# Attention phase: projection groups reordered and the next head's first four score tiles moved in among them, on three engines

A Trainium2 kernel in raw Bass, reviewed for correctness before it was run.

## The reference

~~~python
import numpy as np
import jax
import jax.numpy as jnp
def _softmax(x, axis=-1):
    return jax.nn.softmax(x, axis=axis)
def _gelu(x):
    return jax.nn.gelu(x, approximate=True)
def _silu(x):
    return jax.nn.silu(x)
def _sigmoid(x):
    return jax.nn.sigmoid(x)
def _layernorm(x, axis=-1, eps=1e-05):
    m = jnp.mean(x, axis=axis, keepdims=True)
    v = jnp.var(x, axis=axis, keepdims=True)
    return (x - m) / jnp.sqrt(v + eps)
def _scatter_add(tgt, idx, src, axis=0):
    return tgt.at[idx].add(src)
def _segment_sum(src, seg, n):
    return jax.ops.segment_sum(src, seg, n)
kernel_name = 'mk_prb_d1_jaxref_r4_01b11c'
def setup_inputs(seed: int=0):
    np.random.seed(seed)
    _w = jnp.asarray
    def _L0_attn_setup():
        import jax, jax.numpy as jnp
        import numpy as np
        B, S, HID = (1, 512, 512)
        H, NOPE, ROPE, VDIM = (16, 128, 64, 128)
        QR, KVR = (384, 128)
        IH, ID = (16, 128)
        TOPK = 128
        THETA = 10000.0
        EPS = 1e-06
        SCALE = (NOPE + ROPE) ** (-0.5)
        NEG = -1000000000.0
        def _cos_sin(s, dim, dtype):
            inv = 1.0 / THETA ** (np.arange(0, dim, 2, dtype=np.float32) / dim)
            t = np.arange(s, dtype=np.float32)
            f = np.outer(t, inv)
            emb = np.concatenate([f, f], -1)
            return (jnp.asarray(np.cos(emb), dtype), jnp.asarray(np.sin(emb), dtype))
        def _rope(x, cos, sin):
            x1, x2 = jnp.split(x, 2, axis=-1)
            rot = jnp.concatenate([-x2, x1], axis=-1)
            return x * cos[None, :, None, :] + rot * sin[None, :, None, :]
        def _rmsnorm(x, w):
            v = jnp.mean(x.astype(jnp.float32) ** 2, -1, keepdims=True)
            return (x.astype(jnp.float32) * jax.lax.rsqrt(v + EPS)).astype(x.dtype) * w
        def _layernorm(x, w, b):
            m = jnp.mean(x, -1, keepdims=True)
            v = jnp.var(x, -1, keepdims=True)
            return (x - m) * jax.lax.rsqrt(v + EPS) * w + b
        key = jax.random.key(seed)
        ks = jax.random.split(key, 12)
        g = lambda k, shp: jax.random.normal(k, shp, jnp.float32) * 0.02
        return {'hidden_states': jax.random.normal(ks[0], (B, S, HID), jnp.float32), 'q_a_w': g(ks[1], (QR, HID)), 'q_a_ln_w': jnp.ones((QR,), jnp.float32), 'q_b_w': g(ks[2], (H * (NOPE + ROPE), QR)), 'kv_a_w': g(ks[3], (KVR + ROPE, HID)), 'kv_a_ln_w': jnp.ones((KVR,), jnp.float32), 'kv_b_w': g(ks[4], (H * (NOPE + VDIM), KVR)), 'o_w': g(ks[5], (HID, H * VDIM)), 'idx_wq_b_w': g(ks[6], (IH * ID, QR)), 'idx_wk_w': g(ks[7], (ID, HID)), 'idx_kn_w': jnp.ones((ID,), jnp.float32), 'idx_kn_b': jnp.zeros((ID,), jnp.float32), 'idx_wproj_w': g(ks[8], (IH, HID))}
    _L0_attn_in = _L0_attn_setup()
    def _L0_ffn_setup():
        import jax, jax.numpy as jnp
        import numpy as np
        E = 8
        TOP_K = 2
        D = 512
        M = 1792
        B, S = (2, 512)
        key = jax.random.key(seed)
        kx, kg, k1, k2, k3 = jax.random.split(key, 5)
        x = jax.random.normal(kx, (B, S, D), dtype=jnp.float32)
        gate_w = jax.random.normal(kg, (D, E), dtype=jnp.float32) / np.sqrt(D)
        w1 = jax.random.normal(k1, (E, D, M), dtype=jnp.float32) / np.sqrt(D)
        w2 = jax.random.normal(k2, (E, M, D), dtype=jnp.float32) / np.sqrt(M)
        w3 = jax.random.normal(k3, (E, D, M), dtype=jnp.float32) / np.sqrt(D)
        return {'x': x, 'gate_w': gate_w, 'w1': w1, 'w2': w2, 'w3': w3}
    _L0_ffn_in = _L0_ffn_setup()
    _d = {'L0_attn_hidden_states': _L0_attn_in['hidden_states'], 'L0_attn_q_a_w': _L0_attn_in['q_a_w'], 'L0_attn_q_a_ln_w': _L0_attn_in['q_a_ln_w'], 'L0_attn_q_b_w': _L0_attn_in['q_b_w'], 'L0_attn_kv_a_w': _L0_attn_in['kv_a_w'], 'L0_attn_kv_a_ln_w': _L0_attn_in['kv_a_ln_w'], 'L0_attn_kv_b_w': _L0_attn_in['kv_b_w'], 'L0_attn_o_w': _L0_attn_in['o_w'], 'L0_attn_idx_wq_b_w': _L0_attn_in['idx_wq_b_w'], 'L0_attn_idx_wk_w': _L0_attn_in['idx_wk_w'], 'L0_attn_idx_kn_w': _L0_attn_in['idx_kn_w'], 'L0_attn_idx_kn_b': _L0_attn_in['idx_kn_b'], 'L0_attn_idx_wproj_w': _L0_attn_in['idx_wproj_w'], 'L0_ffn_gate_w': _L0_ffn_in['gate_w'], 'L0_ffn_w1': _L0_ffn_in['w1'], 'L0_ffn_w2': _L0_ffn_in['w2'], 'L0_ffn_w3': _L0_ffn_in['w3']}
    _x0 = _d['L0_attn_hidden_states']
    _d['L0_attn_hidden_states'] = jax.random.normal(jax.random.fold_in(jax.random.key(seed), 1), (2, 1024, 512), dtype=_x0.dtype)
    del _x0
    return _d
def reference(L0_attn_hidden_states, L0_attn_q_a_w, L0_attn_q_a_ln_w, L0_attn_q_b_w, L0_attn_kv_a_w, L0_attn_kv_a_ln_w, L0_attn_kv_b_w, L0_attn_o_w, L0_attn_idx_wq_b_w, L0_attn_idx_wk_w, L0_attn_idx_kn_w, L0_attn_idx_kn_b, L0_attn_idx_wproj_w, L0_ffn_gate_w, L0_ffn_w1, L0_ffn_w2, L0_ffn_w3):
    def _L0_attn_ref(hidden_states, q_a_w, q_a_ln_w, q_b_w, kv_a_w, kv_a_ln_w, kv_b_w, o_w, idx_wq_b_w, idx_wk_w, idx_kn_w, idx_kn_b, idx_wproj_w):
        import jax, jax.numpy as jnp
        import numpy as np
        B, S, HID = (1, 512, 512)
        H, NOPE, ROPE, VDIM = (16, 128, 64, 128)
        QR, KVR = (384, 128)
        IH, ID = (16, 128)
        TOPK = 128
        THETA = 10000.0
        EPS = 1e-06
        SCALE = (NOPE + ROPE) ** (-0.5)
        NEG = -1000000000.0
        def _cos_sin(s, dim, dtype):
            inv = 1.0 / THETA ** (np.arange(0, dim, 2, dtype=np.float32) / dim)
            t = np.arange(s, dtype=np.float32)
            f = np.outer(t, inv)
            emb = np.concatenate([f, f], -1)
            return (jnp.asarray(np.cos(emb), dtype), jnp.asarray(np.sin(emb), dtype))
        def _rope(x, cos, sin):
            x1, x2 = jnp.split(x, 2, axis=-1)
            rot = jnp.concatenate([-x2, x1], axis=-1)
            return x * cos[None, :, None, :] + rot * sin[None, :, None, :]
        def _rmsnorm(x, w):
            v = jnp.mean(x.astype(jnp.float32) ** 2, -1, keepdims=True)
            return (x.astype(jnp.float32) * jax.lax.rsqrt(v + EPS)).astype(x.dtype) * w
        def _layernorm(x, w, b):
            m = jnp.mean(x, -1, keepdims=True)
            v = jnp.var(x, -1, keepdims=True)
            return (x - m) * jax.lax.rsqrt(v + EPS) * w + b
        b, s, _ = hidden_states.shape
        cos, sin = _cos_sin(s, ROPE, hidden_states.dtype)
        qr = _rmsnorm(hidden_states @ q_a_w.T, q_a_ln_w)
        q = (qr @ q_b_w.T).reshape(b, s, H, NOPE + ROPE)
        q_nope, q_pe = (q[..., :NOPE], q[..., NOPE:])
        q_pe = _rope(q_pe, cos, sin)
        ckv = hidden_states @ kv_a_w.T
        c_kv, k_pe = (ckv[..., :KVR], ckv[..., KVR:])
        k_pe = _rope(k_pe[:, :, None, :], cos, sin)
        kv = (_rmsnorm(c_kv, kv_a_ln_w) @ kv_b_w.T).reshape(b, s, H, NOPE + VDIM)
        k_nope, v = (kv[..., :NOPE], kv[..., NOPE:])
        iq = (qr @ idx_wq_b_w.T).reshape(b, s, IH, ID)
        iq = jnp.concatenate([_rope(iq[..., :ROPE], cos, sin), iq[..., ROPE:]], -1)
        ik = _layernorm(hidden_states @ idx_wk_w.T, idx_kn_w, idx_kn_b)
        ik_pe = _rope(ik[:, :, None, :ROPE], cos, sin)[:, :, 0, :]
        ik = jnp.concatenate([ik_pe, ik[..., ROPE:]], -1)
        iw = hidden_states @ idx_wproj_w.T * IH ** (-0.5)
        idx_scores = jnp.einsum('bqh,bhqk->bqk', iw, jax.nn.relu(jnp.einsum('bqhd,bkd->bhqk', iq, ik)))
        causal = jnp.tril(jnp.ones((s, s), bool))
        idx_scores = jnp.where(causal[None], idx_scores, -jnp.inf)
        _, top_idx = jax.lax.top_k(idx_scores, TOPK)
        bi = jnp.arange(b)[:, None, None]
        qi = jnp.arange(s)[None, :, None]
        keep = jnp.zeros((b, s, s), bool).at[bi, qi, top_idx].set(True)
        allowed = keep & causal[None]
        qh = jnp.concatenate([q_nope, q_pe], -1)
        kh = jnp.concatenate([k_nope, jnp.broadcast_to(k_pe, (b, s, H, ROPE))], -1)
        scores = jnp.einsum('bqhd,bkhd->bhqk', qh, kh) * SCALE
        scores = jnp.where(allowed[:, None], scores, NEG)
        attn = jax.nn.softmax(scores, -1)
        out = jnp.einsum('bhqk,bkhd->bqhd', attn, v).reshape(b, s, H * VDIM)
        return out @ o_w.T
    def _L0_ffn_ref(x, gate_w, w1, w2, w3):
        import jax, jax.numpy as jnp
        import numpy as np
        E = 8
        TOP_K = 2
        D = 512
        M = 1792
        B, S = (2, 512)
        b, s, d = x.shape
        x_flat = x.reshape(-1, d)
        router_logits = x_flat @ gate_w
        router_probs = jax.nn.softmax(router_logits, axis=-1)
        topk_w, topk_idx = jax.lax.top_k(router_probs, TOP_K)
        topk_w = topk_w / jnp.sum(topk_w, axis=-1, keepdims=True)
        idx_flat = topk_idx.reshape(-1)
        sort_idx = jnp.argsort(idx_flat)
        x_rep_sort = jnp.take(x_flat, sort_idx // TOP_K, axis=0)
        group_sizes = jnp.bincount(idx_flat, length=E).astype(jnp.int32)
        h = jax.lax.ragged_dot(x_rep_sort, w1, group_sizes)
        h = jax.nn.silu(h) * jax.lax.ragged_dot(x_rep_sort, w3, group_sizes)
        out_sort = jax.lax.ragged_dot(h, w2, group_sizes)
        inv_sort_idx = jnp.argsort(sort_idx)
        out_rep = jnp.take(out_sort, inv_sort_idx, axis=0).reshape(-1, TOP_K, d)
        out = jnp.einsum('tkd,tk->td', out_rep, topk_w)
        return out.reshape(b, s, d)
    x = L0_attn_hidden_states
    xn = _layernorm(x, axis=-1)
    x = x + _L0_attn_ref(xn, L0_attn_q_a_w, L0_attn_q_a_ln_w, L0_attn_q_b_w, L0_attn_kv_a_w, L0_attn_kv_a_ln_w, L0_attn_kv_b_w, L0_attn_o_w, L0_attn_idx_wq_b_w, L0_attn_idx_wk_w, L0_attn_idx_kn_w, L0_attn_idx_kn_b, L0_attn_idx_wproj_w) + _L0_ffn_ref(xn, L0_ffn_gate_w, L0_ffn_w1, L0_ffn_w2, L0_ffn_w3)
    return x
_drawn_inputs = setup_inputs
def setup_inputs(seed=0):
    import zlib
    import numpy as np
    out = dict(_drawn_inputs(seed))
    spreads = {'L0_attn_q_a_ln_w': (1.0, 0.6),
     'L0_attn_kv_a_ln_w': (1.0, 0.6),
     'L0_attn_idx_kn_w': (1.0, 0.6),
     'L0_attn_idx_kn_b': (0.0, 0.8)}
    factors = {'L0_attn_q_a_w': 3.689,
     'L0_attn_q_b_w': 8.0,
     'L0_attn_idx_wq_b_w': 3.75,
     'L0_attn_idx_wk_w': 3.749,
     'L0_attn_idx_wproj_w': 3.76}
    for name, (base, spread) in spreads.items():
        noise = np.random.default_rng([zlib.crc32(name.encode()), seed]).standard_normal(out[name].shape)
        drawn = base * np.exp(spread * noise) if base else spread * noise
        out[name] = jnp.asarray(drawn.astype(out[name].dtype))
    for name, factor in factors.items():
        out[name] = (out[name] * factor).astype(out[name].dtype)
    return out
~~~

## The kernel before

This version passed the check below.

Parts that the change does not touch are left out, as marked.

~~~python
import numpy as np
import concourse.bass as bass
from concourse import mybir
from contextlib import ExitStack
F32 = mybir.dt.float32
F32R = mybir.dt.float32r
I32 = mybir.dt.int32
U32 = mybir.dt.uint32
ALU = mybir.AluOpType
ACT = mybir.ActivationFunctionType
AX = mybir.AxisListType
P = 128
B, S, D = 2, 1024, 512
T = B * S
NT = S // P
KD = D // P
H, NOPE, ROPE, VD = 16, 128, 64, 128
QR, KVR = 384, 128
KQ = QR // P
ID = 128
TOPK = 128
HALF = ROPE // 2
SCALE = float(NOPE + ROPE) ** -0.5
EPS_LN, EPS_RMS = 1e-5, 1e-6
NE, MF = 8, 1792
KM = MF // P
CQ, CKV, CKP, CIK, CIW, CLG = 0, 384, 512, 576, 704, 720
NA = 728
NB = NA - QR
BLK = 256
NBLK = (2 * T - NE) // BLK + NE
ROWS = NBLK * BLK
MASKED = -1.0e30
TAKEN = -3.0e38
EXT = [(i + 1) * P for i in range(NT)]
OFF = [sum(EXT[:i]) for i in range(NT + 1)]
PAIRS = H // 2
NWR = 7
SLAB = 206 * 1024
RT_SHIFTED, RT_MARKED = 1, 14
ROUNDS = TOPK // 8
NPE, NPR, NT0, NT1 = 2, 6, 4, 8
START = NPE + NPR
PER_PAIR = NPE + 2 * (NPR + NT0 + NT1)
FIRST_TILES, LAST_TILES = (1, 2, 3, 4, 5), (6, 7)
def first_group(b, hp, u):
    return b * PAIRS * PER_PAIR + START + hp * PER_PAIR + u * (NT0 + NPR + NT1)
def split_group(b, hp, u, o):
    each = PER_PAIR - NPE
    behind_rotary = u and o >= NT0 + NPE and not (isinstance(hp, int) and hp == PAIRS - 1)
    return b * PAIRS * each + NPR + hp * each + (u * (NT0 + NPR + NT1) + o - (NPE if behind_rotary else 0))
class Ev:
    def __init__(self, sem, credit=0, step=1):
        self.sem, self.credit, self.step = sem, credit, step
    def at(self, n, back=0):
        return (n - (back - 1 - self.credit)) * self.step
def build(nc, io):
    ctx = ExitStack()
    with ctx:
        evs = {"act": [], "dve": [], "pool": [], "pe": [], "sp": []}
        def ev(name, owner, credit=0, step=1):
            e = Ev(ctx.enter_context(nc.semaphore(name)), credit, step)
# ... lines 63 to 67 left out
        ctx.enter_context(nc.sbuf_tensor("slab", [P, SLAB // 4], F32))
# ... lines 69 to 99 left out
        BATCH = cursor[0]
# ... lines 101 to 105 left out
        REGION = cursor[0]
# ... lines 107 to 172 left out
        PT = pair("PT", [P, 2, 512])
# ... lines 174 to 196 left out
        fin = place("fin", [P, 2, D])
        def projection(c, u, part):
            if c < 4:
                return (qn if c < 2 else kT)[part][:, c % 2 * 512:c % 2 * 512 + 512]
            return v_[part][:, u, (c - 4) * 4:(c - 4) * 4 + 4, :]
        banks = ctx.enter_context(nc.psum_tensor("banks", [P, 8, 512]))
        xn_d = nc.dram_tensor("xn_d", (B * NT, P, D), F32, kind="Internal").ap()
        oT_d = nc.dram_tensor("oT_d", (B, H, P, S), F32, kind="Internal").ap()
        part_d = nc.dram_tensor("part_d", (B * NT, P, D), F32, kind="Internal").ap()
        kept_d = [nc.dram_tensor(f"kept_d{i}", (B, P, n), F32R, kind="Internal").ap() for i, n in enumerate((KQ * S, S, 2 * S) * 2)]
        xs_d = nc.dram_tensor("xs_d", (ROWS, D), F32, kind="Internal").ap()
        ys_d = nc.dram_tensor("ys_d", (ROWS, D), F32, kind="Internal").ap()
# ... lines 209 to 214 left out
        phase_end = ctx.enter_context(nc.semaphore("phase_end"))
# ... lines 216 to 339 left out
        def scores_psum(r, width):
            return banks[:, 2 * r:2 * r + 2, :].rearrange("p a c -> p (a c)")[:, 0:width]
        def plain(part):
            return part.bitcast(F32)
        @block.sync
        def _(sp):
# ... lines 346 to 350 left out
            for b in range(B):
# ... lines 352 to 365 left out
                for part, there in zip(kept, kept_d):
                    sp.dma_start(plain(there[b]), plain(part)).then_inc(kept_out.sem, kept_out.step)
                with sp.Fori(0, PAIRS - 1) as hp:
                    for u in range(2):
# ... lines 370 to 438 left out
        def _(act):
# ... lines 440 to 444 left out
            for b in range(B):
# ... lines 446 to 484 left out
                def index_step(hp, u, last):
                    q = b * H + hp * 2 + u
                    for i in range(1, NT):
# ... lines 488 to 491 left out
                        act.activation(relu[:, r, 0:EXT[i]], scores_psum(r, EXT[i]), ACT.Relu).then_inc(relu_ok.sem, relu_ok.step)
                        if i in (2, 4) and not (last and u == 1):
                            queries_hi(q + 1, 1 - u, i // 4)
                    if not last:
                        act.wait_ge(wi_in[u].sem, wi_in[u].at(b * PAIRS + hp + 1))
                        act.activation(wi[0][:, u], wi_raw[:, u], ACT.Copy).then_inc(wi_hi_ok.sem, wi_hi_ok.step)
# ... lines 498 to 510 left out
                barrier(act, 2 * b + 1)
            for b in range(B):
                def pair_weights_hi(p):
                    act.wait_ge(wp_in.sem, wp_in.at(b * PAIRS + p))
                    act.activation(wp[0][:], wp_raw[:], ACT.Copy).then_inc(wp_hi_ok.sem, wp_hi_ok.step)
                def head_weights_hi(h):
                    act.wait_ge(wh_in.sem, wh_in.at(b * H + h))
                    act.activation(wh[0][:], wh_raw[:], ACT.Copy).then_inc(wh_hi_ok.sem, wh_hi_ok.step)
                def rotary_hi(p):
                    for c in range(NPE):
                        act.wait_ge(py_ok.sem, py_ok.at((b * PAIRS + p) * 2 + c))
                        act.activation(qp[0][:, c * 512:c * 512 + 512], py[:, c, :], ACT.Copy).then_inc(qphi_ok.sem, qphi_ok.step)
                def projections_hi(g, o, u):
                    for c in range(NPR):
                        dst, src = projection(c, u, 0), banks[:, 4 + (o + c) % 2, :]
                        if c >= 4:
                            src = src.rearrange("p (t d) -> p t d", t=4)
                        act.wait_ge(sh_full.sem, sh_full.at(g + o + c))
                        act.activation(dst, src, ACT.Copy).then_inc(sh_hi.sem, sh_hi.step)
                def exponentials(h, i):
                    act.wait_ge(masked.sem, masked.at((b * H + h) * NT + i))
                    a = probs[:, OFF[i]:OFF[i + 1]]
                    act.activation(a, a, ACT.Exp, bias=nmax[:, i:i + 1], scale=-1.0,
                                            accum_out=row_sum[:, i:i + 1]).then_inc(exps.sem, exps.step)
                def head_step(hp, u, last):
                    h, g, tail = hp * 2 + u, first_group(b, hp, u), last and u == 1
                    def block_hi(s, kt):
                        jj = 4 * s + kt
                        o = kt if s == 0 else NT0 + (0 if tail else NPR + NPE * u) + kt
                        lo = max(0, kt - 4 * s) * P
                        act.wait_ge(sh_full.sem, sh_full.at(g + o))
                        act.wait_ge(pv_done.sem, pv_done.at((b * H + h) * (NT0 + NT1) + jj, 2))
                        act.activation(PT[0][:, jj % 2, lo:512], banks[:, 4 + o % 2, lo:512], ACT.Copy).then_inc(sh_hi.sem, sh_hi.step)
                    def out_rows(s):
                        act.wait_ge(pv_done.sem, pv_done.at((b * H + h) * (NT0 + NT1) + NT0 + NT1 * s - 1))
                        act.wait_ge(oT_out[s].sem, oT_out[s].at(b * H + h, 1))
                        act.activation(oT[:, s, :], banks[:, 6 + s, :], ACT.Copy).then_inc(oT_read.sem, oT_read.step)
                    if not tail:
                        if u == 1:
                            pair_weights_hi(hp + 1)
                        head_weights_hi(h + 1)
                    block_hi(0, 0)
                    exponentials(h, 4)
                    block_hi(0, 1)
                    exponentials(h, 5)
                    block_hi(0, 2)
                    exponentials(h, 6)
                    block_hi(0, 3)
                    out_rows(0)
                    exponentials(h, 7)
                    if not tail:
                        if u == 1:
                            rotary_hi(hp + 1)
                        projections_hi(g, NT0 + NPE * u, 1 - u)
                    for kt in range(NT1):
                        block_hi(1, kt)
                        if 1 <= kt <= 4 and not tail:
                            exponentials(h + 1, kt - 1)
                    out_rows(1)
                pair_weights_hi(0)
                head_weights_hi(0)
                rotary_hi(0)
                projections_hi(b * PAIRS * PER_PAIR, NPE, 0)
                for i in range(4):
                    exponentials(0, i)
                with act.Fori(0, PAIRS - 1) as hp:
                    for u in range(2):
                        head_step(hp, u, False)
                for u in range(2):
                    head_step(PAIRS - 1, u, True)
                barrier(act, 4 + 2 * b)
                with act.Fori(0, H // 2) as hp:
                    for j in range(2):
                        n = b * H + hp * 2 + j
                        act.wait_ge(o_in[j].sem, o_in[j].at(b * (H // 2) + hp))
                        act.wait_ge(o_mm.sem, o_mm.at(n, 2))
                        act.activation(oTr[0][:, j, :], oT_raw[:, j, :], ACT.Copy).then_inc(ohi_ok.sem, ohi_ok.step)
# ... lines 588 to 633 left out
        def _(dve):
# ... lines 635 to 647 left out
            NTT = B * NT
# ... lines 649 to 734 left out
            for b in range(B):
                if b == 1:
                    begin_best(0)
                with dve.Fori(0, NT // 2) as it:
                    for j in range(2):
# ... lines 740 to 751 left out
                        dve.tensor_scalar(xn[:, j, :], x_sb[:, j, :], ln_mv[:, j, 0:1], ln_r[:, j, 0:1],
                                                     ALU.subtract, ALU.mult).then_inc(normed.sem, normed.step)
                    for j in range(2):
                        n = b * NT + it * 2 + j
                        if b == 1:
                            find_and_take(0, it * 2, LAST_TILES if j else FIRST_TILES)
                        dve.wait_ge(xhi_ok.sem, xhi_ok.at(n))
                        dve.tensor_tensor(xT[1][:, j, :], banks[:, j, :], plain(xT[0][:, j, :]), ALU.subtract).then_inc(xlo_ok.sem, xlo_ok.step)
                    for j in range(2):
                        n = b * NT + it * 2 + j
# ... lines 762 to 778 left out
                        dve.tensor_scalar(nat_q[:, j, 0:QR], banks[:, 2 + 2 * j, 0:QR], r3[:, j, 0:1], None, ALU.mult)
                        dve.tensor_scalar(nat_q[:, j, QR:], bs[:, j, 0:KVR], r3[:, j, 1:2], None, ALU.mult).then_inc(natq_ok.sem, natq_ok.step)
                    for j in range(2):
                        n = b * NT + it * 2 + j
# ... lines 783 to 789 left out
                        dve.tensor_tensor(kpT[1][:, :, cols], banks[:, 7, 0:2 * P].rearrange("p (a c) -> p a c", a=2),
                                          plain(kpT[0][:, :, cols]), ALU.subtract)
                        dve.tensor_tensor(ikT[1][:, cols], banks[:, 7, 2 * P:3 * P], plain(ikT[0][:, cols]), ALU.subtract).then_inc(nlo_ok.sem, nlo_ok.step)
                barrier(dve, 2 * b)
                acc = scores_of[b]
# ... lines 795 to 807 left out
                def index_step(hp, u, last):
                    h = hp * 2 + u
                    q = b * H + h
                    for i in range(1, NT):
                        if i in (1, 4) and not (last and u == 1):
                            queries(q + 1, i // 4)
                        n = q * (NT - 1) + i - 1
# ... lines 815 to 818 left out
                    if b == 1:
                        find_and_take(0, hp + ROUNDS // 2, LAST_TILES if u else FIRST_TILES)
                if b == B - 1:
                    route_start()
# ... lines 823 to 834 left out
            for b in range(B):
# ... lines 836 to 838 left out
                def rotary(g, o, p, c):
                    n, tok = (b * PAIRS + p) * 2 + c, slice(c * 512, c * 512 + 512)
                    bank = 4 + (o + c) % 2
                    dve.wait_ge(sh_full.sem, sh_full.at(g + o + c))
                    dve.wait_ge(py_ok.sem, py_ok.at(n, 1))
                    dve.tensor_tensor(p_scaled[:], banks[:, bank, :], rope_c[:, tok], ALU.mult)
                    dve.tensor_tensor(p_turned[0:64, :], banks[64:128, bank, :], rope_s[64:128, tok], ALU.mult)
                    dve.tensor_tensor(p_turned[64:128, :], banks[0:64, bank, :], rope_s[0:64, tok], ALU.mult).then_inc(sh_read.sem, sh_read.step)
                    dve.wait_ge(sh_read.sem, sh_read.at(g + o + c))
                    dve.wait_ge(qplo_ok.sem, qplo_ok.at(n, 2))
                    dve.tensor_tensor(py[:, c, :], p_scaled[:], p_turned[:], ALU.add).then_inc(py_ok.sem, py_ok.step)
                def rotary_lo(p, c):
                    tok = slice(c * 512, c * 512 + 512)
                    dve.wait_ge(qphi_ok.sem, qphi_ok.at((b * PAIRS + p) * 2 + c))
                    dve.tensor_tensor(qp[1][:, tok], py[:, c, :], plain(qp[0][:, tok]), ALU.subtract).then_inc(qplo_ok.sem, qplo_ok.step)
                def projections_lo(k, o, u, c):
                    dst, src, hi = projection(c, u, 1), banks[:, 4 + (o + c) % 2, :], projection(c, u, 0)
                    if c >= 4:
                        src = src.rearrange("p (t d) -> p t d", t=4)
                    dve.wait_ge(sh_hi.sem, sh_hi.at(k))
                    dve.tensor_tensor(dst, src, plain(hi), ALU.subtract).then_inc(sh_read.sem, sh_read.step)
                def mask_and_max(h, i):
                    behind = in_register(dve, sc_full.at((b * H + h) * NT + i))
                    dve.wait_ge(sc_full.sem, sc_full.step)
                    dve.wait_ge(sc_full.sem, behind)
                    dve.tensor_tensor_reduce(probs[:, OFF[i]:OFF[i + 1]], scores_psum(i % 2, EXT[i]),
                                                        acc[:, OFF[i]:OFF[i + 1]], -SCALE, 3.0e38, ALU.add, ALU.min,
                                                        nmax[:, i:i + 1]).then_inc(masked.sem, masked.step)
                def invert(h, i):
                    dve.wait_ge(exps.sem, exps.at((b * H + h) * NT + i))
                    dve.reciprocal(rinv[:, i:i + 1], row_sum[:, i:i + 1]).then_inc(sums_inv.sem, sums_inv.step)
                def head_step(hp, u, last):
                    h, g, tail = hp * 2 + u, first_group(b, hp, u), last and u == 1
                    def block_lo(s, kt):
                        jj = 4 * s + kt
                        o = kt if s == 0 else NT0 + (0 if tail else NPR + NPE * u) + kt
                        lo = max(0, kt - 4 * s) * P
                        dve.wait_ge(sh_hi.sem, sh_hi.at(split_group(b, hp, u, o)))
                        dve.tensor_tensor(PT[1][:, jj % 2, lo:512], banks[:, 4 + o % 2, lo:512],
                                                      plain(PT[0][:, jj % 2, lo:512]), ALU.subtract).then_inc(sh_read.sem, sh_read.step)
                    def best(*pieces):
                        if b == 0:
                            for what, i in pieces:
                                what(1, h, i)
                    mask_and_max(h, 4)
                    block_lo(0, 0)
                    best((find, 1), (find, 2), (take, 1))
                    mask_and_max(h, 5)
                    invert(h, 4)
                    block_lo(0, 1)
                    best((find, 3), (take, 2))
                    mask_and_max(h, 6)
                    invert(h, 5)
                    block_lo(0, 2)
                    best((find, 4), (take, 3))
                    block_lo(0, 3)
                    invert(h, 6)
                    mask_and_max(h, 7)
                    best((find, 5), (take, 4))
                    if u == 1 and not tail:
                        rotary(g, NT0, hp + 1, 0)
                    invert(h, 7)
                    if not tail:
                        o = NT0 + NPE * u
                        if u == 1:
                            rotary(g, NT0, hp + 1, 1)
                        for c in range(NPR):
                            projections_lo(split_group(b, hp, u, o + c), o, 1 - u, c)
                            if u == 1 and c < NPE:
                                rotary_lo(hp + 1, c)
                    best((find, 6))
                    for kt in range(NT1):
                        block_lo(1, kt)
                        if kt < 4 and not tail:
                            mask_and_max(h + 1, kt)
                        if 1 <= kt <= 4 and not tail:
                            invert(h + 1, kt - 1)
                        if kt == 1:
                            best((take, 5))
                        if kt == 3:
                            best((find, 7))
                        if kt == 5:
                            best((take, 6))
                    best((take, 7))
                for c in range(NPE):
                    rotary(b * PAIRS * PER_PAIR, 0, 0, c)
                for c in range(NPR):
                    projections_lo(b * PAIRS * (PER_PAIR - NPE) + c, NPE, 0, c)
                    if c < NPE:
                        rotary_lo(0, c)
                for i in range(4):
                    mask_and_max(0, i)
                    if i:
                        invert(0, i - 1)
                invert(0, 3)
                with dve.Fori(0, PAIRS - 1) as hp:
                    for u in range(2):
                        head_step(hp, u, False)
                for u in range(2):
                    head_step(PAIRS - 1, u, True)
                if b == 0:
                    end_best(1)
                barrier(dve, 4 + 2 * b)
                with dve.Fori(0, H // 2) as hp:
                    for j in range(2):
                        n = b * H + hp * 2 + j
                        dve.wait_ge(ohi_ok.sem, ohi_ok.at(n))
                        dve.tensor_tensor(oTr[1][:, j, :], oT_raw[:, j, :], plain(oTr[0][:, j, :]), ALU.subtract).then_inc(olo_ok.sem, olo_ok.step)
                dve.wait_ge(o_mm.sem, o_mm.at(b * H + H - 1))
                with dve.Fori(0, NT // 2) as it:
# ... lines 949 to 953 left out
            def up_lo(c, r, q):
                dve.wait_ge(wguhi_ok.sem, wguhi_ok.at(c))
                dve.tensor_tensor(wgu[1][:, q, :], we[:, r, 0:2 * D], plain(wgu[0][:, q, :]), ALU.subtract).then_inc(wgulo_ok.sem, wgulo_ok.step)
            up_lo(0, 0, 0)
            up_lo(1, 1, 1)
            with dve.Fori(0, NBLK) as k:
                for a in range(2):
                    dve.wait_ge(xehi_ok.sem, xehi_ok.at(k * 2 + a))
                    dve.tensor_tensor(xeT[1][:, :, a * P:a * P + P], banks[:, a, :].rearrange("p (k t) -> p k t", k=KD),
                                                  plain(xeT[0][:, :, a * P:a * P + P]), ALU.subtract).then_inc(xelo_ok.sem, xelo_ok.step)
                for m in range(KM):
                    c, q = k * KM + m, m % 2
# ... lines 966 to 968 left out
                    dve.wait_ge(hhi_ok.sem, hhi_ok.at(c))
                    dve.tensor_tensor(hT[1][:, q, :], hf[:, q, :], plain(hT[0][:, q, :]), ALU.subtract).then_inc(hlo_ok.sem, hlo_ok.step)
                    up_lo(c + 2, (m + 2) % NWR, q)
            barrier(dve, 8)
# ... lines 973 to 982 left out
        def _(pool):
# ... lines 984 to 991 left out
            for b in range(B):
                pool.memset(nat_k[:], 0.0).then_inc(nat_clear.sem, nat_clear.step)
                pool.wait_ge(nat_clear.sem, nat_clear.at(b))
                pool.wait_ge(wa_hi_ok.sem, wa_hi_ok.at(b))
                pool.tensor_tensor(wa[1][:], wa_raw[:], plain(wa[0][:]), ALU.subtract).then_inc(wa_lo_ok.sem, wa_lo_ok.step)
                with pool.Fori(0, NT // 2) as it:
                    for j in range(2):
# ... lines 999 to 1012 left out
                        pool.tensor_scalar(ikn[:], bs[:, j, CIK - QR:CIW - QR], ik_mv[:, j, 0:1], r3[:, j, 2:3],
                                                           ALU.subtract, ALU.mult).then_inc(key_step[0].sem, key_step[0].step)
                        pool.tensor_tensor(rk1[:], kp, cos, ALU.mult)
                        pool.tensor_tensor(rk2[:], kp, sin, ALU.mult).then_inc(key_step[1].sem, key_step[1].step)
# ... lines 1017 to 1037 left out
                def weights_lo(q, u):
                    pool.wait_ge(wi_hi_ok.sem, wi_hi_ok.at(q))
                    pool.tensor_tensor(wi[1][:, u], wi_raw[:, u], plain(wi[0][:, u]), ALU.subtract).then_inc(wi_lo_ok.sem, wi_lo_ok.step)
                def queries_lo(q, u):
                    for c in range(2):
                        tok = slice(c * 512, c * 512 + 512)
                        pool.wait_ge(iqhi_ok.sem, iqhi_ok.at(q * 2 + c))
                        pool.tensor_tensor(iqT[1][:, u, tok], iy[:, c, :], plain(iqT[0][:, u, tok]), ALU.subtract).then_inc(iqlo_ok.sem, iqlo_ok.step)
                for u in range(2):
                    weights_lo(b * H + u, u)
# ... lines 1048 to 1062 left out
            for b in range(B):
                def pair_weights_lo(p):
                    pool.wait_ge(wp_hi_ok.sem, wp_hi_ok.at(b * PAIRS + p))
                    pool.tensor_tensor(wp[1][:], wp_raw[:], plain(wp[0][:]), ALU.subtract).then_inc(wp_lo_ok.sem, wp_lo_ok.step)
                def head_weights_lo(h):
                    pool.wait_ge(wh_hi_ok.sem, wh_hi_ok.at(b * H + h))
                    pool.tensor_tensor(wh[1][:], wh_raw[:], plain(wh[0][:]), ALU.subtract).then_inc(wh_lo_ok.sem, wh_lo_ok.step)
                def normalise(h, i):
                    a = probs[:, OFF[i]:OFF[i + 1]]
                    behind = in_register(pool, sums_inv.at((b * H + h) * NT + i))
                    pool.wait_ge(sums_inv.sem, sums_inv.step)
                    pool.wait_ge(sums_inv.sem, behind)
                    pool.tensor_scalar(a, a, rinv[:, i:i + 1], None, ALU.mult).then_inc(p_norm.sem, p_norm.step)
                def head_step(hp, u, last):
                    h, tail = hp * 2 + u, last and u == 1
# ... lines 1078 to 1083 left out
                    if b == 0:
# ... lines 1085 to 1091 left out
                        for k in range(2):
                            pool.indirect_dma_start(xs_d, bass.IndirectOffsetOnAxis(ap=slot_now[:, u, k:k + 1], axis=0),
                                                                  rows[:, u, :], None).then_inc(row_sc[u].sem, row_sc[u].step)
                    if not tail:
                        for i in range(4):
# ... lines 1097 to 1113 left out
                with pool.Fori(0, H // 2) as hp:
                    for j in range(2):
                        n = b * H + hp * 2 + j
                        pool.wait_ge(owhi_ok.sem, owhi_ok.at(n))
                        pool.tensor_tensor(ow[1][:, j, :], ow_raw[:, j, :], plain(ow[0][:, j, :]), ALU.subtract).then_inc(owlo_ok.sem, owlo_ok.step)
                pool.wait_ge(kept_in.sem, kept_in.at(B * len(kept) - 1))
                barrier(pool, 5 + 2 * b)
            pool.wait_ge(wdnhi_ok.sem, wdnhi_ok.at(0))
            pool.tensor_tensor(wdn[1][:, 0, :], we[:, 0, 2 * D:], plain(wdn[0][:, 0, :]), ALU.subtract).then_inc(wdnlo_ok.sem, wdnlo_ok.step)
            with pool.Fori(0, NBLK) as k:
                for m in range(KM):
                    c, q = k * KM + m, m % 2
                    pool.wait_ge(wdnhi_ok.sem, wdnhi_ok.at(c + 1))
                    pool.tensor_tensor(wdn[1][:, 1 - q, :], we[:, (m + 1) % NWR, 2 * D:], plain(wdn[0][:, 1 - q, :]), ALU.subtract).then_inc(wdnlo_ok.sem, wdnlo_ok.step)
            barrier(pool, 8)
            for n in range(B * NT):
# ... lines 1130 to 1136 left out
        def _(pe):
# ... lines 1138 to 1141 left out
            for b in range(B):
# ... lines 1143 to 1171 left out
                def queries(q, u, c):
# ... lines 1173 to 1176 left out
                    for k in range(KQ):
                        last = three(pe, banks[:, 4 + c, :], cut(wi, slice(None), u, k), cut(qrT, slice(None), k, tok), k == 0, k == KQ - 1)
                    last.then_inc(iq_full.sem, iq_full.step)
                def index_step(hp, u, last_pair):
                    q = b * H + hp * 2 + u
                    for i in range(1, NT):
                        if i in (1, 4):
                            if not (last_pair and u == 1):
                                queries(q + 1, 1 - u, i // 4)
                            pe.wait_ge(iqlo_ok.sem, iqlo_ok.at(q * 2 + i // 4))
# ... lines 1187 to 1189 left out
                        for lo in range(0, EXT[i], 512):
                            hi = min(EXT[i], lo + 512)
                            last = three(pe, banks[:, 2 * r + lo // 512, 0:hi - lo], cut(iqT, slice(None), u, slice(i * P, i * P + P)),
                                         cut(ikT, slice(None), slice(lo, hi)))
                        last.then_inc(is_full.sem, is_full.step)
                for c in range(2):
# ... lines 1196 to 1206 left out
                barrier(pe, 2 * b + 1)
            for b in range(B):
                def turn(g, o):
                    pe.wait_ge(sh_read.sem, sh_read.at(g + o, 2))
                    return banks[:, 4 + o % 2, :]
                def rotary(g, o, p):
                    pe.wait_ge(wp_lo_ok.sem, wp_lo_ok.at(b * PAIRS + p))
                    for c in range(NPE):
                        out = turn(g, o + c)
                        for k in range(KQ):
                            last = three(pe, out, cut(wp, slice(None), k), cut(qrT, slice(None), k, slice(c * 512, c * 512 + 512)), k == 0, k == KQ - 1)
                        last.then_inc(sh_full.sem, sh_full.step)
                def project(g, o, h):
                    pe.wait_ge(wh_lo_ok.sem, wh_lo_ok.at(b * H + h))
                    for c in range(NPR):
                        out = turn(g, o + c)
                        tok = slice(c % 2 * 512, c % 2 * 512 + 512)
                        if c < 2:
                            for k in range(KQ):
                                last = three(pe, out, cut(wh, slice(None), slice(k * P, k * P + P)), cut(qrT, slice(None), k, tok), k == 0, k == KQ - 1)
                        elif c < 4:
                            last = three(pe, out, cut(wh, slice(None), slice(384, 512)), cut(ckvT, slice(None), tok))
                        else:
                            for t in range(4):
                                row = ((c - 4) * 4 + t) * P
                                last = three(pe, out[:, t * P:t * P + P], cut(ckvT, slice(None), slice(row, row + P)),
                                             cut(wh, slice(None), slice(512, 640)))
                        last.then_inc(sh_full.sem, sh_full.step)
                def scores(h, u, i):
                    pe.wait_ge(masked.sem, masked.at((b * H + h) * NT + i, 2))
                    rows_i = slice(i * P, i * P + P)
                    for lo in range(0, EXT[i], 512):
                        hi = min(EXT[i], lo + 512)
                        out = banks[:, 2 * (i % 2) + lo // 512, 0:hi - lo]
                        three(pe, out, cut(qn, slice(None), rows_i), cut(kT, slice(None), slice(lo, hi)), True, False)
                        last = three(pe, out, cut(qp, slice(None), rows_i), cut(kpT, slice(None), u, slice(lo, hi)), False, True)
                    last.then_inc(sc_full.sem, sc_full.step)
                def head_step(hp, u, last):
                    h, g, tail = hp * 2 + u, first_group(b, hp, u), last and u == 1
                    second = NT0 + (0 if tail else NPR + NPE * u)
                    def turn_probs(s, kt):
                        out = turn(g, second * s + kt)
                        for i in range(max(4 * s, kt), 4 * s + 4):
                            if kt == 0:
                                pe.wait_ge(p_norm.sem, p_norm.at((b * H + h) * NT + i))
                            last = pe.transpose(out[:, (i - 4 * s) * P:(i - 4 * s + 1) * P],
                                                probs[:, OFF[i] + kt * P:OFF[i] + kt * P + P], ident[:])
                        last.then_inc(sh_full.sem, sh_full.step)
                    def values(s, kt):
                        jj, lo = 4 * s + kt, max(0, kt - 4 * s) * P
                        if kt == 0:
                            pe.wait_ge(oT_read.sem, oT_read.at((b * H + h) * 2 + s, 2))
                        pe.wait_ge(sh_read.sem, sh_read.at(g + second * s + kt))
                        last = three(pe, banks[:, 6 + s, lo:512], cut(v_, slice(None), u, kt), cut(PT, slice(None), jj % 2, slice(lo, 512)),
                                     kt == 0, kt == 4 * s + 3)
                        last.then_inc(pv_done.sem, pv_done.step)
                    scores(h, u, 4)
                    turn_probs(0, 0)
                    scores(h, u, 5)
                    turn_probs(0, 1)
                    values(0, 0)
                    scores(h, u, 6)
                    turn_probs(0, 2)
                    values(0, 1)
                    turn_probs(0, 3)
                    values(0, 2)
                    scores(h, u, 7)
                    values(0, 3)
                    if not tail:
                        if u == 1:
                            rotary(g, NT0, hp + 1)
                        project(g, NT0 + NPE * u, h + 1)
                    for kt in range(NT1):
                        turn_probs(1, kt)
                        if kt < 4 and not tail:
                            if kt == 0:
                                pe.wait_ge(sh_read.sem, sh_read.at(g + second - 1))
                                if u == 1:
                                    pe.wait_ge(qplo_ok.sem, qplo_ok.at((b * PAIRS + hp + 1) * 2 + 1))
                            scores(h + 1, 1 - u, kt)
                        if kt:
                            values(1, kt - 1)
                    values(1, NT1 - 1)
                rotary(b * PAIRS * PER_PAIR, 0, 0)
                project(b * PAIRS * PER_PAIR, NPE, 0)
                pe.wait_ge(sh_read.sem, sh_read.at(b * PAIRS * PER_PAIR + START - 1))
                pe.wait_ge(qplo_ok.sem, qplo_ok.at(b * PAIRS * 2 + 1))
                for i in range(4):
                    scores(0, 0, i)
                with pe.Fori(0, PAIRS - 1) as hp:
                    for u in range(2):
                        head_step(hp, u, False)
                for u in range(2):
                    head_step(PAIRS - 1, u, True)
                barrier(pe, 4 + 2 * b)
                def head_rows(h, j, first):
                    pe.wait_ge(olo_ok.sem, olo_ok.at(b * H + h))
                    pe.wait_ge(owlo_ok.sem, owlo_ok.at(b * H + h))
                    for t in range(NT):
                        last = three(pe, banks[:, t, :], cut(oTr, slice(None), j, slice(t * P, t * P + P)), cut(ow, slice(None), j), first, False)
                    last.then_inc(o_mm.sem, o_mm.step)
                head_rows(0, 0, True)
# ... lines 1309 to 1313 left out
            with pe.Fori(0, NBLK) as k:
# ... lines 1315 to 1321 left out
                def up(m):
# ... lines 1323 to 1325 left out
                    for w in range(2):
                        for c in range(KD):
                            last = three(pe, banks[:, 2 + q, w * BLK:w * BLK + BLK], cut(wgu, slice(None), q, slice(w * D + c * P, w * D + c * P + P)),
                                         cut(xeT, slice(None), c), c == 0, c == KD - 1)
                    last.then_inc(gu_full.sem, gu_full.step)
                def down_rows(m):
# ... lines 1332 to 1336 left out
                    for a in range(2):
                        last = three(pe, banks[:, 6 + a, :], cut(hT, slice(None), q, slice(a * P, a * P + P)), cut(wdn, slice(None), q), m == 0, m == KM - 1)
                    last.then_inc(down.sem, down.step)
                up(0)
# ... lines 1341 to 1345 left out
def tables():
# ... lines 1347 to 1350 left out
    c4, s4 = np.tile(cos.T, (4, 1)), np.tile(sin.T, (4, 1))
# ... lines 1352 to 1365 left out
def kernel(**inputs):
# ... lines 1367 to 1397 left out
    io = {n: nc.dram_tensor(f"in_{n}", a.shape, F32, kind="ExternalInput").ap() for n, a in arrays.items()}
    io["out"] = nc.dram_tensor("out_0", (B, S, D), F32, kind="ExternalOutput").ap()
# ... lines 1400 to 1403 left out
~~~

## The change

The next head's projections are computed in the order `ORDER = (2, 0, 3, 1, 4, 5)`, so the first halves of the keys and queries are ready first. Its score tiles 0 to 3 need only those halves, so the tensor engine issues them between the remaining projections. Masking, exponentials and inversions follow on the vector and scalar engines. Softmax for the next head thus starts earlier, and the stretch that transposes the current head's probabilities carries less foreign work.

~~~diff
--- before.py
+++ after.py
@@ -42,8 +42,9 @@
 NPE, NPR, NT0, NT1 = 2, 6, 4, 8
 START = NPE + NPR
 PER_PAIR = NPE + 2 * (NPR + NT0 + NT1)
 FIRST_TILES, LAST_TILES = (1, 2, 3, 4, 5), (6, 7)
+ORDER = (2, 0, 3, 1, 4, 5)
 def first_group(b, hp, u):
     return b * PAIRS * PER_PAIR + START + hp * PER_PAIR + u * (NT0 + NPR + NT1)
 def split_group(b, hp, u, o):
     each = PER_PAIR - NPE
@@ -519,15 +520,17 @@
                 def rotary_hi(p):
                     for c in range(NPE):
                         act.wait_ge(py_ok.sem, py_ok.at((b * PAIRS + p) * 2 + c))
                         act.activation(qp[0][:, c * 512:c * 512 + 512], py[:, c, :], ACT.Copy).then_inc(qphi_ok.sem, qphi_ok.step)
-                def projections_hi(g, o, u):
-                    for c in range(NPR):
-                        dst, src = projection(c, u, 0), banks[:, 4 + (o + c) % 2, :]
+                def projections_hi(g, o, u, h):
+                    for at, c in enumerate(ORDER):
+                        dst, src = projection(c, u, 0), banks[:, 4 + (o + at) % 2, :]
                         if c >= 4:
                             src = src.rearrange("p (t d) -> p t d", t=4)
-                        act.wait_ge(sh_full.sem, sh_full.at(g + o + c))
+                        act.wait_ge(sh_full.sem, sh_full.at(g + o + at))
                         act.activation(dst, src, ACT.Copy).then_inc(sh_hi.sem, sh_hi.step)
+                        if at >= 3:
+                            exponentials(h, at - 3)
                 def exponentials(h, i):
                     act.wait_ge(masked.sem, masked.at((b * H + h) * NT + i))
                     a = probs[:, OFF[i]:OFF[i + 1]]
                     act.activation(a, a, ACT.Exp, bias=nmax[:, i:i + 1], scale=-1.0,
@@ -560,20 +563,19 @@
                     exponentials(h, 7)
                     if not tail:
                         if u == 1:
                             rotary_hi(hp + 1)
-                        projections_hi(g, NT0 + NPE * u, 1 - u)
+                        projections_hi(g, NT0 + NPE * u, 1 - u, h + 1)
                     for kt in range(NT1):
                         block_hi(1, kt)
-                        if 1 <= kt <= 4 and not tail:
-                            exponentials(h + 1, kt - 1)
+                        if kt == 0 and not tail:
+                            exponentials(h + 1, 3)
                     out_rows(1)
                 pair_weights_hi(0)
                 head_weights_hi(0)
                 rotary_hi(0)
-                projections_hi(b * PAIRS * PER_PAIR, NPE, 0)
-                for i in range(4):
-                    exponentials(0, i)
+                projections_hi(b * PAIRS * PER_PAIR, NPE, 0, 0)
+                exponentials(0, 3)
                 with act.Fori(0, PAIRS - 1) as hp:
                     for u in range(2):
                         head_step(hp, u, False)
                 for u in range(2):
@@ -850,14 +852,21 @@
                 def rotary_lo(p, c):
                     tok = slice(c * 512, c * 512 + 512)
                     dve.wait_ge(qphi_ok.sem, qphi_ok.at((b * PAIRS + p) * 2 + c))
                     dve.tensor_tensor(qp[1][:, tok], py[:, c, :], plain(qp[0][:, tok]), ALU.subtract).then_inc(qplo_ok.sem, qplo_ok.step)
-                def projections_lo(k, o, u, c):
-                    dst, src, hi = projection(c, u, 1), banks[:, 4 + (o + c) % 2, :], projection(c, u, 0)
-                    if c >= 4:
-                        src = src.rearrange("p (t d) -> p t d", t=4)
-                    dve.wait_ge(sh_hi.sem, sh_hi.at(k))
-                    dve.tensor_tensor(dst, src, plain(hi), ALU.subtract).then_inc(sh_read.sem, sh_read.step)
+                def projections_lo(k, o, u, h, rotary_pair):
+                    for at, c in enumerate(ORDER):
+                        dst, src, hi = projection(c, u, 1), banks[:, 4 + (o + at) % 2, :], projection(c, u, 0)
+                        if c >= 4:
+                            src = src.rearrange("p (t d) -> p t d", t=4)
+                        dve.wait_ge(sh_hi.sem, sh_hi.at(k + at))
+                        dve.tensor_tensor(dst, src, plain(hi), ALU.subtract).then_inc(sh_read.sem, sh_read.step)
+                        if rotary_pair is not None and at < NPE:
+                            rotary_lo(rotary_pair, at)
+                        if at >= 4:
+                            invert(h, at - 4)
+                        if at >= 2:
+                            mask_and_max(h, at - 2)
                 def mask_and_max(h, i):
                     behind = in_register(dve, sc_full.at((b * H + h) * NT + i))
                     dve.wait_ge(sc_full.sem, sc_full.step)
                     dve.wait_ge(sc_full.sem, behind)
@@ -901,19 +910,14 @@
                     if not tail:
                         o = NT0 + NPE * u
                         if u == 1:
                             rotary(g, NT0, hp + 1, 1)
-                        for c in range(NPR):
-                            projections_lo(split_group(b, hp, u, o + c), o, 1 - u, c)
-                            if u == 1 and c < NPE:
-                                rotary_lo(hp + 1, c)
+                        projections_lo(split_group(b, hp, u, o), o, 1 - u, h + 1, hp + 1 if u else None)
                     best((find, 6))
                     for kt in range(NT1):
                         block_lo(1, kt)
-                        if kt < 4 and not tail:
-                            mask_and_max(h + 1, kt)
-                        if 1 <= kt <= 4 and not tail:
-                            invert(h + 1, kt - 1)
+                        if kt < 2 and not tail:
+                            invert(h + 1, kt + 2)
                         if kt == 1:
                             best((take, 5))
                         if kt == 3:
                             best((find, 7))
@@ -921,16 +925,10 @@
                             best((take, 6))
                     best((take, 7))
                 for c in range(NPE):
                     rotary(b * PAIRS * PER_PAIR, 0, 0, c)
-                for c in range(NPR):
-                    projections_lo(b * PAIRS * (PER_PAIR - NPE) + c, NPE, 0, c)
-                    if c < NPE:
-                        rotary_lo(0, c)
-                for i in range(4):
-                    mask_and_max(0, i)
-                    if i:
-                        invert(0, i - 1)
+                projections_lo(b * PAIRS * (PER_PAIR - NPE), NPE, 0, 0, 0)
+                invert(0, 2)
                 invert(0, 3)
                 with dve.Fori(0, PAIRS - 1) as hp:
                     for u in range(2):
                         head_step(hp, u, False)
@@ -1215,12 +1213,12 @@
                         out = turn(g, o + c)
                         for k in range(KQ):
                             last = three(pe, out, cut(wp, slice(None), k), cut(qrT, slice(None), k, slice(c * 512, c * 512 + 512)), k == 0, k == KQ - 1)
                         last.then_inc(sh_full.sem, sh_full.step)
-                def project(g, o, h):
+                def project(g, o, h, u, p):
                     pe.wait_ge(wh_lo_ok.sem, wh_lo_ok.at(b * H + h))
-                    for c in range(NPR):
-                        out = turn(g, o + c)
+                    for at, c in enumerate(ORDER):
+                        out = turn(g, o + at)
                         tok = slice(c % 2 * 512, c % 2 * 512 + 512)
                         if c < 2:
                             for k in range(KQ):
                                 last = three(pe, out, cut(wh, slice(None), slice(k * P, k * P + P)), cut(qrT, slice(None), k, tok), k == 0, k == KQ - 1)
@@ -1231,8 +1229,14 @@
                                 row = ((c - 4) * 4 + t) * P
                                 last = three(pe, out[:, t * P:t * P + P], cut(ckvT, slice(None), slice(row, row + P)),
                                              cut(wh, slice(None), slice(512, 640)))
                         last.then_inc(sh_full.sem, sh_full.step)
+                        if at == 2:
+                            pe.wait_ge(sh_read.sem, sh_read.at(g + o + 1))
+                            if u == 0:
+                                pe.wait_ge(qplo_ok.sem, qplo_ok.at((b * PAIRS + p) * 2))
+                        if at >= 2:
+                            scores(h, u, at - 2)
                 def scores(h, u, i):
                     pe.wait_ge(masked.sem, masked.at((b * H + h) * NT + i, 2))
                     rows_i = slice(i * P, i * P + P)
                     for lo in range(0, EXT[i], 512):
@@ -1259,8 +1263,10 @@
                         pe.wait_ge(sh_read.sem, sh_read.at(g + second * s + kt))
                         last = three(pe, banks[:, 6 + s, lo:512], cut(v_, slice(None), u, kt), cut(PT, slice(None), jj % 2, slice(lo, 512)),
                                      kt == 0, kt == 4 * s + 3)
                         last.then_inc(pv_done.sem, pv_done.step)
+                    if u == 0:
+                        pe.wait_ge(qplo_ok.sem, qplo_ok.at((b * PAIRS + hp) * 2 + 1))
                     scores(h, u, 4)
                     turn_probs(0, 0)
                     scores(h, u, 5)
                     turn_probs(0, 1)
@@ -1274,26 +1280,17 @@
                     values(0, 3)
                     if not tail:
                         if u == 1:
                             rotary(g, NT0, hp + 1)
-                        project(g, NT0 + NPE * u, h + 1)
+                        project(g, NT0 + NPE * u, h + 1, 1 - u, hp + u)
                     for kt in range(NT1):
                         turn_probs(1, kt)
-                        if kt < 4 and not tail:
-                            if kt == 0:
-                                pe.wait_ge(sh_read.sem, sh_read.at(g + second - 1))
-                                if u == 1:
-                                    pe.wait_ge(qplo_ok.sem, qplo_ok.at((b * PAIRS + hp + 1) * 2 + 1))
-                            scores(h + 1, 1 - u, kt)
                         if kt:
                             values(1, kt - 1)
                     values(1, NT1 - 1)
                 rotary(b * PAIRS * PER_PAIR, 0, 0)
-                project(b * PAIRS * PER_PAIR, NPE, 0)
+                project(b * PAIRS * PER_PAIR, NPE, 0, 0, 0)
                 pe.wait_ge(sh_read.sem, sh_read.at(b * PAIRS * PER_PAIR + START - 1))
-                pe.wait_ge(qplo_ok.sem, qplo_ok.at(b * PAIRS * 2 + 1))
-                for i in range(4):
-                    scores(0, 0, i)
                 with pe.Fori(0, PAIRS - 1) as hp:
                     for u in range(2):
                         head_step(hp, u, False)
                 for u in range(2):
~~~

## The check

The check is the build for the chip, then a run in the instruction-level simulator with its race detector on. The run must end, and the outputs must be finite and agree with the reference within bounds. The ways it can end:

A. it passes
B. a data race: two accesses to the same memory (SBUF, PSUM or DRAM) that nothing orders, a PSUM bank conflict among them
C. a semaphore race: a wait that different increments can meet, or an increment or clear that is not ordered with a wait and can change what the wait sees
D. deadlock or hang: instructions wait on each other for ever, whether the build finds the cycle, the simulator stops, or the run times out
E. NaN or inf turns up in an output or on the way
F. wrong values: finite, but they differ from the reference by more than the check allows
G. a read of memory that was never written or still holds another tile's data, or an access out of bounds
H. the build refuses the kernel: no space, an operand or instruction that the hardware rules do not allow, or a check of the builder such as low-precision accumulation
I. the chip stops the program with an error

## The review, before the run

**Operands of the early scores.** Tiles 0 to 3 read columns 0:512 of `qn`, `kT` and `qp`. `ORDER` puts `kT` low at position 0 and `qn` low at position 1. Before `scores(h, u, 0)` the PE waits `sh_read.at(g + o + 1)`. DVE raises that after its low-part subtract, which itself waited on `sh_hi`, so both parts are written.
- For an even head, `qplo_ok.at((b * PAIRS + p) * 2)` covers `qp` 0:512. The call passes `p = hp + u`, which is `hp + 1` when it matters.
- For an odd head, `qp` belongs to the same pair and was already awaited.

**Operands of tiles 4 to 7.** These read the upper halves, and the old wait on `g + second - 1` is gone.
- `turn_probs(1, 0)` waits for group `g + second - 2` (position 4). That covers `kT` high (position 2) and `qn` high (position 3).
- `turn_probs(1, 1)` covers position 5, the last values group.
- For head 0 the wait on `START - 1` remains.
- The upper half of `qp` gets the new wait `qplo_ok.at((b * PAIRS + hp) * 2 + 1)` at the start of each even `head_step`.

**Overwrites.** `qn`, `kT` and `qp` have one copy each.
- Their writers wait on `sh_full` of groups issued after `scores(h, u, 7)`. The Trainium skill's TensorE page says matmuls complete in program order, so the old reads are finished.
- While tiles 0 to 3 run, the writes in flight go to columns 512:1024 and to `v_[..][:, 1-u]`. These are disjoint from what the PE reads.
- `wh` for the next head is rewritten only after ACT waited on position 5's `sh_full`.

**PSUM.** `turn(g, o + at)`, ACT and DVE all use bank `4 + (o + at) % 2`. Every `g` and projection `o` is even (8, 38, 18; 2, 4, 6), so the alternation holds. Scores 0 to 3 use banks 0 and 2, guarded by `masked` two tiles back. Tiles 0 and 1 need head h's masks 6 and 7, which DVE issues before the projections.

**Softmax buffers.**
- `probs` tiles 0 to 3 were last read by `turn_probs(0, ...)`, ahead of the new scores on the PE; `sc_full` carries that order. Later transposes read only tiles 4 to 7.
- `nmax` and `row_sum`: DVE's earlier `invert(h, i)` waited on the old exponential, and ACT waits on the new mask.
- `rinv` 0 to 3: `p_norm` was awaited by `turn_probs(0, 0)`, which reaches DVE through `sh_full` and `sh_hi`.

**Counts.** `masked`, `exps`, `sums_inv` and `sc_full` still advance 4, 5, 6, 7, then 0, 1, 2, 3 of the next head. ACT does 0 to 2 within the projections and 3 after `block_hi(1, 0)`. DVE inverts 0 and 1 inside, then 2 and 3 at `kt` 0 and 1. `split_group(b, hp, u, o)` plus `at` equals the old `split_group(..., o + c)`, because the rotary test already holds at `o = 6`. The batch still has 8 + 7·38 + 30 = 304 shared groups, so batch 1's base is right.

**Deadlock, the doubtful place.** The four engines interlock tightly, position by position:
- Position 2: the PE waits for position 1's read and rotary low part 0, both earlier on DVE. DVE then reads position 2 and masks tile 0.
- Position 3: `turn` needs position 1's read. ACT evacuates, then exponentiates tile 0, already masked by DVE at position 2.
- Position 4: `turn` needs position 2's read, and `scores` 2 needs mask 0. DVE inverts tile 0 after ACT's position 3, then masks tile 2.
- Position 5: `turn` needs position 3's read, and `scores` 3 needs mask 1. ACT reaches its copy after exponential 1, whose mask came from DVE's position 3.
- After that, exponential 3 precedes `block_hi(1, 1)`, and `invert(h + 1, 3)` follows `block_lo(1, 1)`.

No wait points forward. The prologue follows the same pattern, with `rotary_hi(0)` before the projections. The tail skips the whole block.

**Numerics and build.** The matmuls and splits are the same and only reordered. Operand shapes and the number of `in_register` uses per head are unchanged.

The least trust goes to the position 2 to 5 interlock and the removed whole-projection wait. Both close.

Chances: A 91, B 3, C 1, D 2, E 0.5, F 1, G 0.5, H 0.5, I 0.5.
Forecast: A

## The result

The version passed the check.

## Why

The run ended with matching outputs and no race report. The lines below explain this.

**Early operands.** `ORDER = (2, 0, 3, 1, 4, 5)` puts `kT` 0:512 at position 0 and `qn` 0:512 at position 1. Before tile 0 the tensor engine runs `pe.wait_ge(sh_read.sem, sh_read.at(g + o + 1))`. The vector engine raises that count with its low-part subtract, after its wait on `sh_hi`, so both parts of both operands exist. For an even head, `qplo_ok.at((b * PAIRS + p) * 2)` covers `qp` 0:512. Waiting only for `g + o` would have left `qn` 0:512 unordered with tile 0 (not run).

**Late operands.** Tiles 4 to 7 also use the upper columns.
- `turn_probs(1, 0)` waits two groups back. For an even head that is group `g + 10 - 2 = g + 8`, position 4 of a projection that starts at `g + 4`. For an odd head it is `g + 12 - 2 = g + 10`, position 4 of one that starts at `g + 6`.
- Each earlier subtract adds to the same `sh_read`, so the count includes `kT` high (position 2) and `qn` high (position 3).
- `turn_probs(1, 1)` covers position 5, the last half of `v_`.
- `qp` high has its own wait at the start of each even head, `qplo_ok.at((b * PAIRS + hp) * 2 + 1)`.

**PSUM.** All three users choose the bank by position: `turn(g, o + at)` on the tensor engine and `4 + (o + at) % 2` on the other two. Had a reader kept `c`, position 1 (`c = 0`) would have read bank 4 while the matmul wrote bank 5, because `o` is 2, 4 or 6 (not run). The score banks keep their guard, `masked.at(..., 2)`. Tiles 0 and 1 rest on masks 6 and 7 of the head before, which the vector engine issues ahead of the projections.

**No cycle.** In code order:
- Tensor engine: projection `at`, then tile `at - 2` for `at >= 2`.
- Scalar engine: copy `at`, then exponential `at - 3` for `at >= 3`.
- Vector engine: subtract `at`, then inversion `at - 4`, then mask `at - 2`.

Projection `at` needs subtract `at - 2`. Tiles 2 and 3 need masks 0 and 1, which follow subtracts 2 and 3. Exponential 0, behind copy 3, needs mask 0, behind subtract 2. Inversion 0, behind subtract 4, needs exponential 0. Every wait between these steps thus names something at an earlier position, or at the same position on an engine higher in this list.

The slack is finite. With `exponentials(h, at - 1)` in the same place, the scalar engine would hold copy 4 behind exponential 2. Mask 2 follows subtract 4, which needs copy 4, so the program would stop (not run).

**Counts.** The four softmax semaphores still advance through tiles 4 to 7, then 0 to 3 of the next head. The exponentials are 0 to 2 among the copies and 3 after `block_hi(1, 0)`. The inversions are 0 and 1 inside `projections_lo`, then `invert(h + 1, kt + 2)`. Shared groups per batch are 8 + 7·38 + 30 = 304 = `PAIRS * PER_PAIR`, so the next batch starts at the right number.

**Reused buffers.** Tiles 0 to 3 of `probs` are rewritten only after `sc_full`, which the tensor engine raises behind the transposes `turn_probs(0, ...)` that read them.

**Not settled.** No run with any one of these waits removed is shown, so none is proved necessary. Parts of the GpSimd head step and the semaphore credits are left out above. Nothing shows whether the new order is faster.

## On a chip

The pass says nothing of time on a chip, and no chip run is shown. The Trainium skill's ScalarE page reports `exp` off by up to 165 ULP on trn2, measured over inputs in [1, 2), and up to 187 ULP over [-10, 10], computed from the tables; whether the simulator models that error is not shown, so the margin against the reference is open there.

## The review in hindsight

The forecast was right. The step that decided it was the walk over positions 2 to 5, where the main waits of the tensor, scalar and vector engines were matched with a step at the same or an earlier position. The arithmetic for the removed wait on `g + second - 1` mattered as much: it showed that `turn_probs(1, 0)` and `turn_probs(1, 1)` supply the same guarantee.

There is one real gap. The review speaks of four engines that interlock, yet its walk follows three. GpSimd supplies `wh_lo_ok`, awaited at the start of `project`, and `p_norm`, awaited by `turn_probs(1, 0)` and by the next head's `turn_probs(0, 0)`. Neither wait falls between the projection positions, so the conclusion stands, but the review does not say so. Part of GpSimd's head step is left out above, so its order could not be checked in full.

A smaller looseness: it says that the writers of `qp` wait on `sh_full`. `rotary_hi` waits on `py_ok`, which the vector engine raises after its own `sh_full` wait.

## What to carry to other kernels

When work is reordered inside a shared rotation of banks, check that every engine picks the bank and the semaphore count by position, and only the data by item number. When a wait for the whole result is replaced by a wait for part of it, list every later reader of the rest and name the count that now covers it. When steps of several in-order engines are interleaved, write each engine's list by position and check that no wait names a step that itself depends on the waiter's later work.
